# A change to a kernel

A Trainium2 kernel in raw Bass for eight cores. Each change is traced through the code before it is run; then its result is given, and at the end why.

## The inputs

From the reference program:

~~~python
kernel_name = 'mk_seq_preln_d1_jaxref_1024_893905'
def setup_inputs(seed: int = 0):
    np.random.seed(seed)
    _w = jnp.asarray
    def _L0_attn_setup():
        import jax, jax.numpy as jnp
        import numpy as np
        DIM = 1024
        EXPAND = 2
        INNER = DIM * EXPAND
        B = 4
        S = 2048
        EPS = 1e-06
        def _linear_params(key, fan_in, fan_out):
            kw, kb = jax.random.split(key)
            bound = 1.0 / np.sqrt(fan_in)
            w = jax.random.uniform(kw, (fan_out, fan_in), jnp.float32, -bound, bound)
            b = jax.random.uniform(kb, (fan_out,), jnp.float32, -bound, bound)
            return (w, b)
        key = jax.random.key(seed)
        ks = jax.random.split(key, 8)
        x = jax.random.normal(ks[0], (B, S, DIM), jnp.float32)
        in_w, in_b = _linear_params(ks[1], DIM, INNER)
        gate_w, gate_b = _linear_params(ks[2], DIM, INNER)
        b_w, b_b = _linear_params(ks[3], INNER, INNER)
        c_w, c_b = _linear_params(ks[4], INNER, INNER)
        d_w, d_b = _linear_params(ks[5], INNER, INNER)
        out_w, out_b = _linear_params(ks[6], INNER, DIM)
        a_log = jnp.zeros((INNER,), jnp.float32)
        norm_w = jnp.ones((DIM,), jnp.float32)
        return {'x': x, 'norm_w': norm_w, 'in_w': in_w, 'in_b': in_b, 'gate_w': gate_w, 'gate_b': gate_b, 'b_w': b_w, 'b_b': b_b, 'c_w': c_w, 'c_b': c_b, 'd_w': d_w, 'd_b': d_b, 'out_w': out_w, 'out_b': out_b, 'a_log': a_log}
    _L0_attn_in = _L0_attn_setup()
    def _L0_ffn_setup():
        import jax, jax.numpy as jnp
        import numpy as np
        DIM = 1024
        HIDDEN = 3072
        SCALE = 1.0 / 127.0
        def _dequant(w_int, dtype):
            return w_int.astype(dtype) * jnp.asarray(SCALE, dtype)
        key = jax.random.key(seed)
        k_x, k_g, k_u, k_d = jax.random.split(key, 4)
        x = jax.random.normal(k_x, (4, 2048, DIM), dtype=jnp.float32)
        w_gate = jax.random.randint(k_g, (HIDDEN, DIM), -127, 128, dtype=jnp.int32)
        w_up = jax.random.randint(k_u, (HIDDEN, DIM), -127, 128, dtype=jnp.int32)
        w_down = jax.random.randint(k_d, (DIM, HIDDEN), -127, 128, dtype=jnp.int32)
        return {'x': x, 'w_gate': w_gate, 'w_up': w_up, 'w_down': w_down}
    _L0_ffn_in = _L0_ffn_setup()
    _d = {
        "L0_attn_x": _L0_attn_in["x"],
        "L0_attn_norm_w": _L0_attn_in["norm_w"],
        "L0_attn_in_w": _L0_attn_in["in_w"],
        "L0_attn_in_b": _L0_attn_in["in_b"],
        "L0_attn_gate_w": _L0_attn_in["gate_w"],
        "L0_attn_gate_b": _L0_attn_in["gate_b"],
        "L0_attn_b_w": _L0_attn_in["b_w"],
        "L0_attn_b_b": _L0_attn_in["b_b"],
        "L0_attn_c_w": _L0_attn_in["c_w"],
        "L0_attn_c_b": _L0_attn_in["c_b"],
        "L0_attn_d_w": _L0_attn_in["d_w"],
        "L0_attn_d_b": _L0_attn_in["d_b"],
        "L0_attn_out_w": _L0_attn_in["out_w"],
        "L0_attn_out_b": _L0_attn_in["out_b"],
        "L0_attn_a_log": _L0_attn_in["a_log"],
        "L0_ffn_w_gate": _L0_ffn_in["w_gate"],
        "L0_ffn_w_up": _L0_ffn_in["w_up"],
        "L0_ffn_w_down": _L0_ffn_in["w_down"],
    }
    _x0 = _d["L0_attn_x"]
    _d["L0_attn_x"] = jax.random.normal(jax.random.fold_in(jax.random.key(seed), 1), (8, 4096, 1024), dtype=_x0.dtype)
    del _x0
    return _d
~~~

## The kernel

This version passes the check below. Parts that the changes do not touch are left out, as marked.

~~~python
import contextlib
import numpy as np
import concourse.bass as bass
import concourse.mybir as mybir
from concourse.bass_utils import run_bass_kernel_spmd
F32 = mybir.dt.float32
BF16 = mybir.dt.bfloat16
I32 = mybir.dt.int32
AF = mybir.ActivationFunctionType
ALU = mybir.AluOpType
P = 128
DM = 1024
INNER = 2048
HID = 3072
DK = DM // P
IK = INNER // P
HK = HID // P
L = 512
FFS = 1.0 / 127.0
EPS_LN = 1e-5
EPS_RMS = 1e-6
# ... lines 22 to 32 stand in the diff
    toks = NC * L
    nc = bass.Bass("TRN2", target_bir_lowering=False)
    d_x = nc.dram_tensor("x", [DM, toks], F32, kind="ExternalInput").ap()
    d_y = nc.dram_tensor("y", [DM, toks], F32, kind="ExternalOutput").ap()
    d_bias = nc.dram_tensor("bias", [P, 96], F32, kind="ExternalInput").ap()
    d_nw = nc.dram_tensor("nw", [P, DK], F32, kind="ExternalInput").ap()
    d_ob = nc.dram_tensor("ob", [P, DK], F32, kind="ExternalInput").ap()
    dw_d1 = nc.dram_tensor("dw_d1", [IK // 2, P, 2 * 4 * P], F32, kind="ExternalInput").ap()
    dw_d = nc.dram_tensor("dw_d", [IK - 4, P, UNIT], F32, kind="ExternalInput").ap()
    dw_ok = nc.dram_tensor("dw_ok", [IK // 2, P, 2 * DM], F32, kind="ExternalInput").ap()
    dw_o = nc.dram_tensor("dw_o", [DK, P, UNIT], F32, kind="ExternalInput").ap()
    dw_a = nc.dram_tensor("dw_a", [16, P, UNIT], F32, kind="ExternalInput").ap()
    dw_b = nc.dram_tensor("dw_b", [32, P, UNIT], F32, kind="ExternalInput").ap()
# ... lines 46 to 52 stand in the diff
    with contextlib.ExitStack() as ctx:
        e = ctx.enter_context
        def sb(name, shape, dt=F32):
            return e(nc.sbuf_tensor(name, shape, dt))
        def sem(name):
            return e(nc.semaphore(name))
        s_bias = sb("s_bias", [P, 96])
        s_a = sb("s_a", [P, IK])
        s_h = sb("s_h", [P, IK])
        s_nw = sb("s_nw", [P, DK])
# ... lines 63 to 66 left out
        s_x = sb("s_x", [P, 3, DK, L])
        s_xn = sb("s_xn", [P, 2, DK, L], BF16)
        s_u = sb("s_u", [P, 2 * IK * L], BF16)
        s_y = sb("s_y", [P, 2 * IK * L], BF16)
        s_mean = sb("s_mean", [P, L])
        s_r = sb("s_r", [P, L])
        s_rr = sb("s_rr", [P, L])
        s_t = sb("s_t", [P, L])
        s_sum = sb("s_sum", [P, L])
        s_sqs = sb("s_sqs", [P, L])
# ... lines 77 to 83 stand in the diff
        pb = [e(nc.psum_tensor(f"pb{i}", [P, 512], F32)) for i in range(8)]
        u_v = s_u[:].rearrange("p (s k t) -> p s k t", s=2, k=IK)
        y_v = s_y[:].rearrange("p (s k t) -> p s k t", s=2, k=IK)
# ... lines 87 to 92 stand in the diff
        m_x = [sem(f"m_x{f}") for f in range(DK)]
# ... lines 94 to 99 stand in the diff
        m_w = [sem(f"m_w{i}") for i in range(NS)]
        m_cf = [sem(f"m_cf{i}") for i in range(6)]
        m_cn = [sem(f"m_cn{i}") for i in range(3)]
        m_so = sem("m_so")
        p_fold = sem("p_fold")
# ... lines 105 to 110 stand in the diff
        p_st = sem("p_st")
        v_init = sem("v_init")
# ... lines 113 to 115 left out
        v_fd = sem("v_fd")
# ... lines 117 to 121 left out
        v_sr1 = sem("v_sr1")
        v_xn = sem("v_xn")
# ... lines 124 to 129 stand in the diff
        v_sub2 = sem("v_sub2")
        v_xn2 = sem("v_xn2")
# ... lines 132 to 137 left out
        a_sh = sem("a_sh")
        a_hi = sem("a_hi")
        a_r = sem("a_r")
# ... lines 141 to 167 stand in the diff
            return c if c < 2 else 4 * (c // 2) + c % 2
        def norm_2(c):
            return 4 * (c // 2) + 2 + c % 2
        def cast_val(n):
            return 16 * (n // NS + (1 if n % NS >= 4 else 0))
        def pe_program(t):
            def wait_bank(n, i):
                n -= 3
                if n < 0:
                    return
                if n < FOLD_G:
                    t.wait_ge(a_fold, 2 * n + i + 1)
                    return
# ... lines 181 to 192 stand in the diff
                        t.wait_ge(v_x2, 8 * c + 2 * (r - 24) + i + 1)
            def wait_unit(n):
                if n < CAST_U:
                    t.wait_ge(m_d[n % NS], cast_val(n))
                else:
                    first = CAST_U + (n - CAST_U) % NS
                    t.wait_ge(m_w[n % NS], 16 * ((n - first) // NS + 1))
            def stats(q):
                t.wait_ge(v_lo, 2 * q + 2)
                if q >= 1:
                    t.wait_ge(v_mo, 4 * q)
# ... lines 204 to 209 stand in the diff
                    for i in range(8):
                        mm = t.matmul(pb[i][:], d1_v[:, k, P * (i // 2):P * (i // 2) + P],
                                      o_v[:, k, 512 * (i % 2):512 * (i % 2) + 512],
                                      start=k == 0, stop=k == IK - 1)
                        if k == IK - 1:
                            mm.then_inc(p_fold, 1)
            for it in range(4, IK):
                wait_unit(it)
                for h in range(2):
                    wait_bank(it, h)
                    for k in range(IK):
                        mm = t.matmul(bank(it, h)[:], s_w[:, it % NS, k], o_v[:, k, 512 * h:512 * h + 512],
                                      start=k == 0, stop=k == IK - 1)
                    mm.then_inc(p_fold, 1)
# ... lines 224 to 229 left out
                elif it == 14:
                    t.wait_ge(v_mo, 8)
                    t.wait_ge(v_ob, 1)
                    for j in range(DK):
                        for k in range(IK):
                            mm = t.matmul(pb[7][:, 2 * j:2 * j + 2], o_v[:, k, P * j:P * j + P], s_db[:, k],
                                          start=k == 0, stop=k == IK - 1)
                    mm.then_inc(p_ob, 1)
            for p in range(NP):
                for j in range(IK):
                    n = unit_a(p, j)
                    wait_unit(n)
                    for s in range(2):
                        c, b = 2 * p + s, pair_a(p, j, s)
                        for i in range(2):
                            wait_bank(b, i)
                            for k in range(DK):
                                if j == 0 and i == 0:
                                    t.wait_ge(v_xn, 8 * c + k + 1)
# ... lines 249 to 267 stand in the diff
                        b, i = pair_o(c, j), j % 2
# ... lines 269 to 271 left out
                        for k in range(IK):
                            t.matmul(bank(b, i)[:], s_w[:, n % NS, k], u_v[:, s, k],
                                     start=k == 0, stop=False)
# ... lines 275 to 281 stand in the diff
                        mm.then_inc(p_o, 1)
                        if s == 1 and j == 1:
                            stats(norm_2(c - 1))
                for s in range(2):
                    c = 2 * p + s
                    for jh in range(HK):
                        n, b = unit_f(c, jh), pair_f(c, jh)
                        wait_unit(n)
                        for i in range(2):
                            wait_bank(b, i)
                            for k in range(DK):
                                if jh == 0 and i == 0:
                                    t.wait_ge(v_xn2, 8 * c + k + 1)
                                mm = t.matmul(bank(b, i)[:], s_w[:, n % NS, 8 * i + k], s_xn[:, s, k],
                                              start=k == 0, stop=k == DK - 1)
                            mm.then_inc(p_f, 1)
# ... lines 298 to 301 left out
                    for j in range(DK):
                        b, i = pair_n(c, j), j % 2
                        wait_bank(b, i)
                        for k in range(HK):
# ... lines 306 to 311 left out
                            mm = t.matmul(bank(b, i)[:], s_w[:, n % NS, tile % 16], h_v[:, k],
# ... lines 313 to 316 left out
        def dve_program(v):
# ... lines 318 to 326 left out
            def add_sum(q, x, f):
                if f == 0:
                    return
                if f == 1:
# ... lines 331 to 333 left out
                    v.tensor_add(s_sum[:], x[:, 0], x[:, 1]).then_inc(v_s, 1)
                else:
                    v.wait_ge(v_s, 7 * q + f - 1)
                    v.tensor_add(s_sum[:], s_sum[:], x[:, f]).then_inc(v_s, 1)
            def add_sq(q, f):
# ... lines 339 to 341 left out
                if f == 1:
                    v.tensor_add(s_sqs[:], s_sq[:, 0], s_sq[:, 1]).then_inc(v_q, 1)
                else:
                    v.wait_ge(v_q, 7 * q + f - 1)
                    v.tensor_add(s_sqs[:], s_sqs[:], s_sq[:, f % 2]).then_inc(v_q, 1)
            def low_parts(q):
                if q >= 1:
# ... lines 349 to 355 stand in the diff
            def moments(q):
                last_apply(q)
                v.wait_ge(p_st, 2 * q + 1)
                v.tensor_scalar(s_mean[:], pb[6][:], 1.0 / DM, None, ALU.mult).then_inc(v_mo, 1)
                v.wait_ge(p_st, 2 * q + 2)
                v.tensor_scalar(s_t[:], pb[7][:], 1.0 / DM, None, ALU.mult).then_inc(v_mo, 1)
                v.wait_ge(v_mo, 4 * q + 1)
                v.scalar_tensor_tensor(s_rr[:], s_mean[:], -1.0, s_mean[:], ALU.mult,
                                       ALU.mult).then_inc(v_mo, 1)
                v.wait_ge(v_mo, 4 * q + 3)
                v.scalar_tensor_tensor(s_rr[:], s_t[:], EPS_LN, s_rr[:], ALU.add,
                                       ALU.add).then_inc(v_mo, 1)
            def rms_argument(c):
                v.wait_ge(a_rm, 3 * c + 1)
                v.tensor_scalar(s_rr[:], s_rr[:], -EPS_LN, 1.0 + EPS_RMS, ALU.mult,
                                ALU.add).then_inc(v_ra, 1)
            def apply_1(c, f):
                x, sr = s_x[:, c % 3], s_sr[:, f % 2]
                if f >= 2:
                    v.wait_ge(v_w, 8 * c + f - 1)
# ... lines 376 to 381 left out
                v.tensor_sub(sr, x[:, f], s_mean[:]).then_inc(v_sub1, 1)
                v.wait_ge(v_sub1, 8 * c + f + 1)
                v.tensor_mul(sr, sr, s_r[:]).then_inc(v_sr1, 1)
                v.wait_ge(v_sr1, 8 * c + f + 1)
                v.scalar_tensor_tensor(s_xn[:, c % 2, f], sr, s_nw[:, f:f + 1], s_rr[:],
                                       ALU.mult, ALU.mult).then_inc(v_xn, 1)
                v.tensor_add(x[:, f], x[:, f], sr).then_inc(v_w, 1)
            def apply_2(c, f):
                x, sr = s_x[:, c % 3], s_sr[:, f % 2]
                if f >= 2:
                    v.wait_ge(v_xn2, 8 * c + f - 1)
                elif f == 0:
                    last_apply(norm_2(c))
                    v.wait_ge(a_r, 2 * norm_2(c) + 2)
                    v.wait_ge(p_a, 64 * (c // 2) + 64)
# ... lines 397 to 402 stand in the diff
                v.wait_ge(m, 16)
            v.wait_ge(a_db, 1)
            v.tensor_sub(s_db[:, :, 1], s_bias[:, 64:80], s_db[:, :, 0]).then_inc(v_ob, 1)
            for c in range(2):
                for f in range(DK):
                    v.wait_ge(m_xs[c][f], 16)
                    add_sum(c, s_x[:, c], f)
# ... lines 410 to 421 left out
            v.tensor_copy(s_obt[:], pb[7][:, 0:2 * DK]).then_inc(v_ob, 1)
# ... lines 423 to 427 left out
            for p in range(NP):
                for j in range(IK):
                    for s in range(2):
                        m, b = 32 * p + 2 * j + s, pair_a(p, j, s)
                        v.wait_ge(p_a, 2 * m + 1)
# ... lines 433 to 462 stand in the diff
                    v.wait_ge(v_w, 8 * c + 8)
                    for j in range(DK):
                        b = pair_o(c, j)
                        v.wait_ge(p_o, 8 * c + j + 1)
                        v.scalar_tensor_tensor(x[:, j], bank(b, j % 2)[:], s_ob[:, j:j + 1], x[:, j],
                                               ALU.add, ALU.add).then_inc(v_x1, 1)
# ... lines 469 to 471 left out
                        if j >= 1:
                            v.wait_ge(v_x1, 8 * c + j + 1)
# ... lines 474 to 535 left out
        def act_program(s_):
            def square(q, x, f):
                if f >= 2:
                    s_.wait_ge(v_q, 7 * q + max(1, f - 2))
                elif q >= 1:
                    s_.wait_ge(v_q, 7 * q)
                s_.activation(s_sq[:, f % 2], x[:, f], AF.Square).then_inc(a_sq, 1)
            def high_parts(q):
                if q >= 1:
# ... lines 545 to 553 stand in the diff
            def inv_std(q):
                s_.wait_ge(v_mo, 4 * q + 4)
                s_.activation(s_t[:], s_rr[:], AF.Ln).then_inc(a_r, 1)
                s_.wait_ge(a_r, 2 * q + 1)
                s_.activation(s_r[:], s_t[:], AF.Exp, scale=-0.5).then_inc(a_r, 1)
# ... lines 559 to 568 left out
            s_.activation(s_a[:], s_bias[:, 80:96], AF.Sigmoid, scale=-1.0).then_inc(a_a, 1)
            s_.activation(s_db[:, :, 0], s_bias[:, 64:80], AF.Identity).then_inc(a_db, 1)
# ... lines 571 to 594 left out
            for p in range(NP):
                for j in range(IK):
                    for s in range(2):
                        m, b = 32 * p + 2 * j + s, pair_a(p, j, s)
                        s_.wait_ge(p_a, 2 * m + 2)
                        if j >= 1:
                            s_.wait_ge(v_u, m - 1)
                        elif p >= 1:
# ... lines 603 to 618 stand in the diff
                    for j in range(DK):
                        if s == 1 and j == 0:
                            high_parts(q - 1)
                        s_.wait_ge(v_x1, 8 * c + j + 1)
                        square(q, s_x[:, c % 3], j)
                        if s == 1 and j == 1:
                            inv_std(q - 1)
                for s in range(2):
                    c = 2 * p + s
                    for jh in range(HK):
# ... lines 629 to 632 left out
                        else:
                            s_.wait_ge(v_scan, 32 * p + 32)
# ... lines 635 to 647 left out
                        elif p + 1 < NP:
# ... lines 649 to 654 left out
                            elif jh == 21:
# ... lines 656 to 660 left out
        def wait_free(q, n):
            n -= NS
            if n < FOLD_U:
                q.wait_ge(p_fold, max(8, 2 * n + 2))
# ... lines 665 to 679 stand in the diff
                    q.wait_ge(p_n, 8 * c + (16 * (r - 24) + 15) // HK + 1)
        def pool_program(g):
            def load(n, src):
                if n >= NS:
                    wait_free(g, n)
                g.dma_start(s_w[:, n % NS].rearrange("p k j -> p (k j)"),
                            src).then_inc(m_d[n % NS], 16)
            def cast(i):
                if i < 16:
                    g.dma_start(cw_f[i], dw_f[i]).then_inc(m_cf[i // 4], 16)
                elif i < 24:
                    g.dma_start(cw_o[2 * (i - 16) + 1], dw_o[i - 16]).then_inc(m_co[(i - 16) // 4], 16)
                elif i < 32:
# ... lines 693 to 698 stand in the diff
                            dw_ok[k0 // 2, :, DM * i:DM * (i + nk)]).then_inc(m, 16)
                g.dma_start(d1_v[:, k0:k0 + nk].rearrange("p k i -> p (k i)"),
                            dw_d1[k0 // 2, :, 4 * P * i:4 * P * (i + nk)]).then_inc(m, 16)
            for it in range(4, IK):
                load(it, dw_d[it - 4])
            for j in range(16):
                load(unit_a(0, j), dw_a[j])
# ... lines 706 to 714 stand in the diff
                g.wait_ge(p_o, i + 1)
# ... lines 716 to 719 left out
            for c in range(NC - 1):
                for j in range(DK):
                    g.wait_ge(v_x2, 8 * c + j + 1)
                    if c >= 1:
# ... lines 724 to 730 stand in the diff
                        g.dma_start(s_x[:, c % 3, f],
                                    d_x[P * f:P * f + P, (c + 3) * L:(c + 4) * L]).then_inc(m_x[f], 16)
            for j in range(DK):
                g.wait_ge(m_y[j], 16 * (NC - 1))
        def sp_program(q):
            def load(n, src):
                wait_free(q, n)
                q.dma_start(s_w[:, n % NS].rearrange("p k j -> p (k j)"),
                            src).then_inc(m_w[n % NS], 16)
            def save(n, dst):
                q.wait_ge(m_d[n % NS], cast_val(n))
                q.dma_start(dst, s_w[:, n % NS].rearrange("p k j -> p (k j)")
                            ).then_inc(m_wb[n % NS], 16)
            for m, (dst, src) in zip(m_const, ((s_bias, d_bias), (s_nw, d_nw), (s_ob, d_ob))):
                q.dma_start(dst[:], src).then_inc(m, 16)
            for c in range(2):
                q.wait_ge(m_f[(5, 8)[c]], 32)
                for f in range(DK):
                    q.dma_start(s_x[:, c, f], d_x[P * f:P * f + P, c * L:c * L + L]
                                ).then_inc(m_xs[c][f], 16)
            cw_od = cw_o.rearrange("(m i) p k -> i p m k", i=2)[0]
            for j in range(16):
                if j == 9:
                    q.wait_ge(a_fold, 32)
# ... lines 755 to 768 stand in the diff
                        q.wait_ge(m_so, 16)
                    for j in range(16):
                        if c == 0 and j % 8 == 0:
                            q.wait_ge(m_co[j // 8], 64)
                        load(unit_o(c, j // 2, j % 2), cw_o[j])
# ... lines 774 to 784 left out
            for j in range(DK):
                q.wait_ge(v_x2, 8 * c + j + 1)
                q.dma_start(d_y[P * j:P * j + P, c * L:c * L + L],
                            s_x[:, c % 3, j]).then_inc(m_ye[j], 16)
# ... lines 789 to 807 left out
def _prep_host(inputs):
# ... lines 809 to 824 left out
    out = dict(
# ... lines 826 to 832 left out
        dw_b=asc(np.stack([units(w("b_w")), units(w("c_w"))], axis=1).reshape(32, P, UNIT)),
# ... lines 834 to 857 left out
~~~

## The check

Each version is built for the chip and then run in the instruction-level simulator with its race detector on. The run must end, and the outputs must be finite and agree with the reference within bounds. A version can fail by a data race, a semaphore race, a deadlock, NaN or inf, wrong values, a read of memory that it has not written, or a refusal by the build. The simulator fills memory that was never written with NaN and refuses most reads of bytes that still belong to an earlier tile.

## Change 1, to the kernel above

~~~diff
--- before.py
+++ after.py
@@ -22,11 +22,15 @@
 UNIT = 16 * P
 NS = 11
 FOLD_U = IK
-PAIR_U = 16 + 32 + 2 * (16 + 24 + 12)
+REST_U = 2 * (16 + 24 + 12)
+PAIR_U = 16 + 32 + REST_U
+PAIR_S = 16 + 56 + REST_U
+QW = 8 * P
+ROWS = tuple(i // 2 + 8 * (i % 2) for i in range(IK))
 CAST_U = FOLD_U + 16 + 32
 SLICES = ((0, 1), (1, 1)) + tuple((k, 2) for k in range(2, IK, 2))
 FOLD_G = 16
-PAIR_G = 128
+PAIR_G = 129
 def build_nc(n_chunks=8):
     NC = n_chunks
     NP = NC // 2
@@ -46,7 +50,7 @@
     dw_f = nc.dram_tensor("dw_f", [24, P, UNIT], I32, kind="ExternalInput").ap()
     dw_n = nc.dram_tensor("dw_n", [12, P, UNIT], I32, kind="ExternalInput").ap()
     cw_a = nc.dram_tensor("cw_a", [16, P, UNIT], BF16, kind="Internal").ap()
-    cw_b = nc.dram_tensor("cw_b", [32, P, UNIT], BF16, kind="Internal").ap()
+    cw_s = nc.dram_tensor("cw_s", [8, P, 14 * QW], BF16, kind="Internal").ap()
     cw_f = nc.dram_tensor("cw_f", [24, P, UNIT], BF16, kind="Internal").ap()
     cw_n = nc.dram_tensor("cw_n", [12, P, UNIT], BF16, kind="Internal").ap()
     cw_o = nc.dram_tensor("cw_o", [16, P, UNIT], BF16, kind="Internal").ap()
@@ -77,7 +81,7 @@
         s_sq = sb("s_sq", [P, 2, L])
         s_sr = sb("s_sr", [P, 2, L])
         s_hl = sb("s_hl", [P, 2, L], BF16)
-        s_sh = sb("s_sh", [P // 2, 2, L])
+        s_sh = sb("s_sh", [P, 2, L])
         s_hs = sb("s_hs", [P, 2, L])
         s_gb = sb("s_gb", [P, 2, L])
         s_w = sb("s_w", [P, NS, 16, P], BF16)
@@ -87,6 +91,21 @@
         h_v = s_u[:, 0:HK * L].rearrange("p (k t) -> p k t", k=HK)
         o_v = s_u[:].rearrange("p (k m) -> p k m", k=IK)
         d1_v = s_w[:, 0:4].rearrange("p u k j -> p (u k j)").rearrange("p (k i) -> p k i", k=IK)
+        xn_k = [s_xn[:, i // 8, i % 8] for i in range(16)]
+        sq_b = s_sq[:].rearrange("p i t -> p (i t)").bitcast(BF16).rearrange("p (i t) -> p i t", i=4)
+        sh_b = s_sh[:].rearrange("p i t -> p (i t)").bitcast(BF16).rearrange("p (i t) -> p i t", i=4)
+        def x_b(i):
+            return s_x[:, i].rearrange("p f t -> p (f t)").bitcast(BF16)
+        def usum(p, x, k):
+            if x < 4:
+                i = 8 * (x - 2) + k
+                return x_b((2 * p + 2) % 3)[:, L * i:L * i + L]
+            if x == 4:
+                return (sq_b if k < 4 else sh_b)[:, k % 4]
+            return xn_k[8 * (x - 5) + k]
+        wsum = [s_xn[:].rearrange("p s k t -> p (s k t)")[:, 0:5 * QW], x_b(2)[:, 0:5 * QW]]
+        t_bc = [[s_gb[:, 0], s_gb[:, 1]], [s_sum[:], s_sqs[:]]]
+        t_hs = [[s_hs[:, 0], s_hs[:, 1]], [s_sr[:, 0], s_sr[:, 1]]]
         od_v = s_y[:].rearrange("p (m k j) -> p m k j", m=DK, k=IK)
         m_const = [sem(f"m_const{i}") for i in range(3)]
         m_xs = [[sem(f"m_xs{c}{f}") for f in range(DK)] for c in range(2)]
@@ -94,6 +113,7 @@
         m_y = [sem(f"m_y{f}") for f in range(DK)]
         m_f = [sem(f"m_f{i}") for i in range(len(SLICES))]
         m_co = [sem(f"m_co{i}") for i in range(2)]
+        m_ws = [sem(f"m_ws{i}") for i in range(2)]
         m_ye = [sem(f"m_ye{f}") for f in range(DK)]
         m_d = [sem(f"m_d{i}") for i in range(NS)]
         m_wb = [sem(f"m_wb{i}") for i in range(NS)]
@@ -105,6 +125,7 @@
         p_ob = sem("p_ob")
         p_a = sem("p_a")
         p_b = sem("p_b")
+        p_s = sem("p_s")
         p_o = sem("p_o")
         p_f = sem("p_f")
         p_n = sem("p_n")
@@ -124,6 +145,16 @@
         v_w = sem("v_w")
         v_u = sem("v_u")
         v_scan = sem("v_scan")
+        v_ws = sem("v_ws")
+        v_us = sem("v_us")
+        v_c12 = sem("v_c12")
+        v_m1c22 = sem("v_m1c22")
+        v_m3c22 = sem("v_m3c22")
+        v_c22 = sem("v_c22")
+        v_m7c11 = sem("v_m7c11")
+        v_m1c11 = sem("v_m1c11")
+        v_c11 = sem("v_c11")
+        v_c21 = sem("v_c21")
         v_hc = sem("v_hc")
         v_y = sem("v_y")
         v_x1 = sem("v_x1")
@@ -141,27 +172,40 @@
         a_rm = sem("a_rm")
         a_sig = sem("a_sig")
         a_b = sem("a_b")
+        a_m5 = sem("a_m5")
+        a_m2 = sem("a_m2")
+        g_y = sem("g_y")
         a_silu = sem("a_silu")
+        def base(p):
+            return FOLD_U + (PAIR_U + PAIR_S * (p - 1) if p else 0)
+        def rest(p):
+            return base(p) + (PAIR_S if p else PAIR_U) - REST_U
+        def product_bank(g, x):
+            return pb[(7 * (g % 16) + x) % 8]
         def unit_a(p, j):
-            return FOLD_U + PAIR_U * p + j
-        def unit_b(p, j, i):
-            return FOLD_U + PAIR_U * p + 16 + 2 * j + i
+            return base(p) + j
+        def unit_b(pos, i):
+            return base(0) + 16 + 2 * pos + i
+        def unit_s(p, j, q):
+            return base(p) + 16 + 7 * j + q
         def unit_o(c, j, i):
-            return FOLD_U + PAIR_U * (c // 2) + 48 + 16 * (c % 2) + 2 * j + i
+            return rest(c // 2) + 16 * (c % 2) + 2 * j + i
         def unit_f(c, jh):
-            return FOLD_U + PAIR_U * (c // 2) + 80 + 36 * (c % 2) + jh
+            return rest(c // 2) + 32 + 36 * (c % 2) + jh
         def unit_n(c, i):
-            return FOLD_U + PAIR_U * (c // 2) + 80 + 36 * (c % 2) + 24 + i
+            return rest(c // 2) + 32 + 36 * (c % 2) + 24 + i
+        def group(p, j, i):
+            return 16 * (p - 1) + 2 * j + i
         def pair_a(p, j, s):
             return FOLD_G + PAIR_G * p + 2 * j + s
-        def pair_b(p, j, s):
-            return FOLD_G + PAIR_G * p + 32 + 2 * j + s
+        def pair_b(pos, s):
+            return FOLD_G + 32 + 2 * pos + s
         def pair_o(c, j):
-            return FOLD_G + PAIR_G * (c // 2) + 64 + 4 * (c % 2) + j // 2
+            return FOLD_G + PAIR_G * (c // 2) + 65 + 4 * (c % 2) + j // 2
         def pair_f(c, jh):
-            return FOLD_G + PAIR_G * (c // 2) + 72 + 28 * (c % 2) + jh
+            return FOLD_G + PAIR_G * (c // 2) + 73 + 28 * (c % 2) + jh
         def pair_n(c, j):
-            return FOLD_G + PAIR_G * (c // 2) + 96 + 28 * (c % 2) + j // 2
+            return FOLD_G + PAIR_G * (c // 2) + 97 + 28 * (c % 2) + j // 2
         def bank(n, i):
             return pb[2 * (n % 3) + i]
         def norm_1(c):
@@ -181,12 +225,23 @@
                 p, r = divmod(n - FOLD_G, PAIR_G)
                 if r < 32:
                     t.wait_ge(v_u, 32 * p + r + 1)
-                elif r < 64:
-                    t.wait_ge(v_y if i else a_b, 32 * p + r - 32 + 1)
-                elif r < 72:
-                    t.wait_ge(v_x1, 16 * p + 2 * (r - 64) + i + 1)
-                else:
-                    c, r = 2 * p + (r - 72) // 28, (r - 72) % 28
+                elif r < 65:
+                    if p == 0:
+                        r = {62: 62, 63: 63, 64: 61}.get(r, r)
+                        t.wait_ge(v_y if i else a_b, r - 32 + 1)
+                    elif r == 62:
+                        if i:
+                            t.wait_ge(a_m5, group(p, 7, 1) + 1)
+                        else:
+                            t.wait_ge(v_c21, group(p, 7, 0) + 1)
+                    elif r == 63:
+                        t.wait_ge(v_m3c22 if i else a_m2, group(p, 7, 1) + 1)
+                    else:
+                        t.wait_ge(v_m7c11 if i else v_m1c11, group(p, 7, 1) + 1)
+                elif r < 73:
+                    t.wait_ge(v_x1, 16 * p + 2 * (r - 65) + i + 1)
+                else:
+                    c, r = 2 * p + (r - 73) // 28, (r - 73) % 28
                     if r < 24:
                         t.wait_ge(v_hf if i else a_silu, 24 * c + r + 1)
                     else:
@@ -204,6 +259,28 @@
                 for i in range(2):
                     t.matmul(pb[6 + i][:], s_ones[:], s_hl[:, i], start=True,
                              stop=True).then_inc(p_st, 1)
+            def block_bc(p, j, i):
+                g = group(p, j, i)
+                free = (a_m5, a_m2, v_m3c22, v_m1c11, v_m7c11, v_c22, v_c21)
+                def product(x, rhs):
+                    h = 7 * i + x
+                    n = unit_s(p, j, h // 2)
+                    if h % 2 == 0 or x == 0:
+                        wait_unit(n)
+                    if x >= 1 and 2 * j + i >= 1:
+                        t.wait_ge(free[x - 1], g)
+                    elif x == 0 and 2 * j + i >= 2:
+                        t.wait_ge(free[6], g - 1)
+                    for k in range(8):
+                        if j == 0 and i == 0 and x >= 2:
+                            t.wait_ge(v_us, 40 * (p - 1) + (24 if x < 5 else 8 * x - 16 + k + 1))
+                        mm = t.matmul(product_bank(g, x)[:], s_w[:, n % NS, 8 * (h % 2) + k], rhs[k],
+                                      start=k == 0, stop=k == 7)
+                    mm.then_inc(p_s, 1)
+                product(0, [u_v[:, 1, 8 + k] for k in range(8)])
+                product(1, [u_v[:, 0, k] for k in range(8)])
+                for x in range(2, 7):
+                    product(x, [usum(p, x, k) for k in range(8)])
             for (k0, nk), m in zip(SLICES, m_f):
                 t.wait_ge(m, 32)
                 for k in range(k0, k0 + nk):
@@ -249,19 +326,25 @@
                                 mm = t.matmul(bank(b, i)[:], s_w[:, n % NS, 8 * i + k], s_xn[:, s, k],
                                               start=k == 0, stop=k == DK - 1)
                             mm.then_inc(p_a, 1)
-                for j in range(IK):
-                    for i in range(2):
-                        n = unit_b(p, j, i)
-                        wait_unit(n)
-                        for s in range(2):
-                            b = pair_b(p, j, s)
-                            wait_bank(b, i)
-                            if j == 0 and i == 0:
-                                t.wait_ge(v_u, 32 * p + 31 + s)
-                            for k in range(IK):
-                                mm = t.matmul(bank(b, i)[:], s_w[:, n % NS, k], u_v[:, s, k],
-                                              start=k == 0, stop=k == IK - 1)
-                            mm.then_inc(p_b, 1)
+                if p == 0:
+                    for pos in range(IK):
+                        for i in range(2):
+                            n = unit_b(pos, i)
+                            wait_unit(n)
+                            for s in range(2):
+                                b = pair_b(pos, s)
+                                wait_bank(b, i)
+                                if pos == 0 and i == 0:
+                                    t.wait_ge(v_u, 31 + s)
+                                for k in range(IK):
+                                    mm = t.matmul(bank(b, i)[:], s_w[:, n % NS, k], u_v[:, s, k],
+                                                  start=k == 0, stop=k == IK - 1)
+                                mm.then_inc(p_b, 1)
+                else:
+                    t.wait_ge(v_u, 32 * p + 32)
+                    for j in range(8):
+                        for i in range(2):
+                            block_bc(p, j, i)
                 for s in range(2):
                     c = 2 * p + s
                     for j in range(DK):
@@ -275,7 +358,10 @@
                         n = unit_o(c, j, 1)
                         wait_unit(n)
                         if j == 0:
-                            t.wait_ge(v_y, 32 * p + 31 + s)
+                            if p == 0:
+                                t.wait_ge(v_y, 31 + s)
+                            else:
+                                t.wait_ge(g_y, 32 * p)
                         for k in range(IK):
                             mm = t.matmul(bank(b, i)[:], s_w[:, n % NS, k], y_v[:, s, k],
                                           start=False, stop=k == IK - 1)
@@ -349,7 +435,7 @@
                     v.wait_ge(p_st, 2 * q)
                 for i, total in ((0, s_sum), (1, s_sqs)):
                     v.wait_ge(a_sh, 2 * q + i + 1)
-                    v.tensor_add(total[0:64], total[0:64], s_sh[:, i]).then_inc(v_fd, 1)
+                    v.tensor_add(total[0:64], total[0:64], s_sh[0:64, i]).then_inc(v_fd, 1)
                 for i, total in ((0, s_sum), (1, s_sqs)):
                     v.wait_ge(a_hi, 2 * q + i + 1)
                     v.tensor_sub(s_hl[64:128, i], total[0:64], s_hl[0:64, i]).then_inc(v_lo, 1)
@@ -397,6 +483,105 @@
                 v.tensor_sub(sr, x[:, f], s_mean[:]).then_inc(v_sub2, 1)
                 v.wait_ge(v_sub2, 8 * c + f + 1)
                 v.tensor_mul(s_xn[:, c % 2, f], sr, s_r[:]).then_inc(v_xn2, 1)
+            def scan(m, row, b, hs):
+                v.tensor_tensor_scan(hs, s_a[:, row:row + 1].broadcast_to((P, L)), b,
+                                     s_h[:, row:row + 1], ALU.mult, ALU.add).then_inc(v_scan, 1)
+                v.wait_ge(v_scan, m + 1)
+                v.tensor_copy(s_h[:, row:row + 1], hs[:, L - 1:L]).then_inc(v_hc, 1)
+            def w_sums(j, i):
+                g = 2 * j + i
+                out = wsum[g % 2]
+                w = []
+                for pos in (2 * j, 2 * j + 1):
+                    n = unit_b(pos, i)
+                    v.wait_ge(m_d[n % NS], cast_val(n))
+                    for h in range(2):
+                        w.append(s_w[:, n % NS, 8 * h:8 * h + 8].rearrange("p k j -> p (k j)"))
+                w11, w12, w21, w22 = w
+                if g >= 2:
+                    v.wait_ge(m_ws[g % 2], 32 * (g // 2))
+                v.tensor_add(out[:, 0:QW], w11, w12).then_inc(v_ws, 1)
+                v.tensor_add(out[:, QW:2 * QW], w21, w22).then_inc(v_ws, 1)
+                v.tensor_add(out[:, 2 * QW:3 * QW], w11, w22).then_inc(v_ws, 1)
+                v.tensor_sub(out[:, 3 * QW:4 * QW], w12, w22).then_inc(v_ws, 1)
+                v.tensor_sub(out[:, 4 * QW:5 * QW], w21, w11).then_inc(v_ws, 1)
+            def first_bc():
+                for pos in range(IK):
+                    row = ROWS[pos]
+                    for s in range(2):
+                        m = 2 * pos + s
+                        if m >= 2:
+                            v.wait_ge(v_y, m - 1)
+                        if s == 1:
+                            v.wait_ge(v_hc, m)
+                        v.wait_ge(a_b, m + 1)
+                        scan(m, row, s_gb[:, s], s_hs[:, s])
+                    w_sums(pos // 2, pos % 2)
+                    for s in range(2):
+                        m, b = 2 * pos + s, pair_b(pos, s)
+                        v.wait_ge(p_b, 4 * pos + 3 + s)
+                        v.scalar_tensor_tensor(y_v[:, s, row], bank(b, 1)[:], s_bias[:, 48 + row:49 + row],
+                                               s_hs[:, s], ALU.add, ALU.mult).then_inc(v_y, 1)
+            def u_sum(p, x, k):
+                u11, u12, u21, u22 = u_v[:, 0, k], u_v[:, 1, k], u_v[:, 0, 8 + k], u_v[:, 1, 8 + k]
+                out = usum(p, x, k)
+                if x == 2:
+                    v.tensor_sub(out, u12, u22).then_inc(v_us, 1)
+                elif x == 3:
+                    v.tensor_add(out, u11, u22).then_inc(v_us, 1)
+                elif x == 4:
+                    v.tensor_add(out, u21, u22).then_inc(v_us, 1)
+                elif x == 5:
+                    v.tensor_add(out, u11, u12).then_inc(v_us, 1)
+                else:
+                    v.tensor_sub(out, u21, u11).then_inc(v_us, 1)
+            def block(p, j, i):
+                g = group(p, j, i)
+                m5, m2, m3, m1, m7, m6, m4 = (product_bank(g, x) for x in range(7))
+                lo = s_bias[:, 32 + 16 * i + j:33 + 16 * i + j]
+                hi = s_bias[:, 40 + 16 * i + j:41 + 16 * i + j]
+                (c11, c12), (c21, c22) = t_bc
+                v.wait_ge(p_s, 7 * g + 3)
+                v.wait_ge(a_m5, g + 1)
+                v.scalar_tensor_tensor(c12, m3[:], lo, s_mean[:], ALU.add, ALU.add).then_inc(v_c12, 1)
+                if j == 0 and i == 0:
+                    for k in range(8):
+                        u_sum(p, 6, k)
+                v.wait_ge(p_s, 7 * g + 4)
+                v.wait_ge(a_m2, g + 1)
+                v.scalar_tensor_tensor(c22, m1[:], hi, s_r[:], ALU.add, ALU.subtract).then_inc(v_m1c22, 1)
+                v.wait_ge(v_m1c22, g + 1)
+                v.tensor_add(c22, m3[:], c22).then_inc(v_m3c22, 1)
+                v.wait_ge(p_s, 7 * g + 5)
+                v.scalar_tensor_tensor(c11, m7[:], lo, s_mean[:], ALU.add, ALU.subtract).then_inc(v_m7c11, 1)
+                v.wait_ge(v_m7c11, g + 1)
+                v.tensor_add(c11, m1[:], c11).then_inc(v_m1c11, 1)
+                v.wait_ge(p_s, 7 * g + 6)
+                v.wait_ge(v_m3c22, g + 1)
+                v.tensor_add(c22, m6[:], c22).then_inc(v_c22, 1)
+                v.wait_ge(p_s, 7 * g + 7)
+                v.wait_ge(v_m1c11, g + 1)
+                v.tensor_add(c11, m4[:], c11).then_inc(v_c11, 1)
+                v.scalar_tensor_tensor(c21, m4[:], hi, s_r[:], ALU.add, ALU.add).then_inc(v_c21, 1)
+            def bc(p):
+                v.wait_ge(p_a, 64 * p + 64)
+                v.wait_ge(v_w, 16 * p + 16)
+                for k in range(8):
+                    u_sum(p, 5, k)
+                for j in range(8):
+                    y0 = 32 * p + 4 * j
+                    if p >= 2 or j >= 1:
+                        v.wait_ge(g_y, y0 - 32)
+                    block(p, j, 0)
+                    g = group(p, j, 0)
+                    for m, (done, r, s) in enumerate(((v_c11, 0, 0), (v_c12, 0, 1),
+                                                      (v_c21, 1, 0), (v_c22, 1, 1))):
+                        if s == 1:
+                            v.wait_ge(v_hc, y0 + m)
+                        v.wait_ge(done, g + 1)
+                        scan(y0 + m, j + 8 * r, t_bc[r][s], t_hs[r][s])
+                    v.wait_ge(v_hc, y0 + 4)
+                    block(p, j, 1)
             v.memset(s_ones[:], 1.0).then_inc(v_init, 1)
             v.memset(s_h[:], 0.0).then_inc(v_init, 1)
             for m in m_const:
@@ -433,30 +618,21 @@
                         v.wait_ge(a_sig, m + 1)
                         v.scalar_tensor_tensor(u_v[:, s, j], bank(b, 0)[:], s_bias[:, j:j + 1],
                                                s_gb[:, s], ALU.add, ALU.mult).then_inc(v_u, 1)
+                    if p >= 1 and j >= 8:
+                        if j == 8:
+                            for m in m_y:
+                                v.wait_ge(m, 32 * p)
+                        v.wait_ge(v_u, 32 * p + 2 * j + 2)
+                        for x in (2, 3, 4):
+                            u_sum(p, x, j - 8)
                 if p == 0:
                     v.wait_ge(a_a, 1)
                     v.wait_ge(v_init, 2)
                     v.wait_ge(m_so, 16)
-                for j in range(IK):
-                    for s in range(2):
-                        m = 32 * p + 2 * j + s
-                        if m >= 2:
-                            v.wait_ge(v_y, m - 1)
-                        if j == 0 and s == 0 and p >= 1:
-                            v.wait_ge(v_hc, m)
-                        elif s == 1:
-                            v.wait_ge(v_hc, m)
-                        v.wait_ge(a_b, m + 1)
-                        v.tensor_tensor_scan(s_hs[:, s], s_a[:, j:j + 1].broadcast_to((P, L)),
-                                             s_gb[:, s], s_h[:, j:j + 1],
-                                             ALU.mult, ALU.add).then_inc(v_scan, 1)
-                        v.wait_ge(v_scan, m + 1)
-                        v.tensor_copy(s_h[:, j:j + 1], s_hs[:, s, L - 1:L]).then_inc(v_hc, 1)
-                    for s in range(2):
-                        m, b = 32 * p + 2 * j + s, pair_b(p, j, s)
-                        v.wait_ge(p_b, 64 * p + 4 * j + 3 + s)
-                        v.scalar_tensor_tensor(y_v[:, s, j], bank(b, 1)[:], s_bias[:, 48 + j:49 + j],
-                                               s_hs[:, s], ALU.add, ALU.mult).then_inc(v_y, 1)
+                    v.wait_ge(p_a, 64)
+                    first_bc()
+                else:
+                    bc(p)
                 for s in range(2):
                     c = 2 * p + s
                     x, q = s_x[:, c % 3], norm_2(c)
@@ -545,9 +721,9 @@
                     s_.wait_ge(p_st, 2 * q)
                     s_.wait_ge(v_fd, 2 * q)
                 s_.wait_ge(v_s, 7 * q + 7)
-                s_.activation(s_sh[:, 0], s_sum[64:128], AF.Identity).then_inc(a_sh, 1)
+                s_.activation(s_sh[0:64, 0], s_sum[64:128], AF.Identity).then_inc(a_sh, 1)
                 s_.wait_ge(v_q, 7 * q + 7)
-                s_.activation(s_sh[:, 1], s_sqs[64:128], AF.Identity).then_inc(a_sh, 1)
+                s_.activation(s_sh[0:64, 1], s_sqs[64:128], AF.Identity).then_inc(a_sh, 1)
                 for i, total in ((0, s_sum), (1, s_sqs)):
                     s_.wait_ge(v_fd, 2 * q + i + 1)
                     s_.activation(s_hl[0:64, i], total[0:64], AF.Identity).then_inc(a_hi, 1)
@@ -603,16 +779,30 @@
                             s_.wait_ge(v_hf, 48 * p)
                         s_.activation(s_gb[:, s], bank(b, 1)[:], AF.Sigmoid,
                                       bias=s_bias[:, 16 + j:17 + j]).then_inc(a_sig, 1)
-                for j in range(IK):
-                    for s in range(2):
-                        m, b = 32 * p + 2 * j + s, pair_b(p, j, s)
-                        s_.wait_ge(p_b, 64 * p + 4 * j + 1 + s)
-                        if j >= 1:
-                            s_.wait_ge(v_scan, m - 1)
-                        else:
-                            s_.wait_ge(v_u, 32 * p + 31 + s)
-                        s_.activation(s_gb[:, s], bank(b, 0)[:], AF.Identity,
-                                      bias=s_bias[:, 32 + j:33 + j]).then_inc(a_b, 1)
+                if p == 0:
+                    for pos in range(IK):
+                        row = ROWS[pos]
+                        for s in range(2):
+                            m, b = 2 * pos + s, pair_b(pos, s)
+                            s_.wait_ge(p_b, 4 * pos + 1 + s)
+                            if pos >= 1:
+                                s_.wait_ge(v_scan, m - 1)
+                            else:
+                                s_.wait_ge(v_u, 31 + s)
+                            s_.activation(s_gb[:, s], bank(b, 0)[:], AF.Identity,
+                                          bias=s_bias[:, 32 + row:33 + row]).then_inc(a_b, 1)
+                else:
+                    for j in range(8):
+                        for i in range(2):
+                            g = group(p, j, i)
+                            s_.wait_ge(p_s, 7 * g + 1)
+                            if g >= 1:
+                                s_.wait_ge(v_m7c11, g)
+                            s_.activation(s_mean[:], product_bank(g, 0)[:], AF.Identity).then_inc(a_m5, 1)
+                            s_.wait_ge(p_s, 7 * g + 2)
+                            if g >= 1:
+                                s_.wait_ge(v_c21, g)
+                            s_.activation(s_r[:], product_bank(g, 1)[:], AF.Identity).then_inc(a_m2, 1)
                 for s in range(2):
                     c = 2 * p + s
                     q = norm_2(c)
@@ -665,15 +855,21 @@
                 return
             if n < CAST_U:
                 q.wait_ge(m_wb[n % NS], 16 * ((n - FOLD_U - (n - FOLD_U) % NS) // NS + 1))
-            p, r = divmod(n - FOLD_U, PAIR_U)
+            p = 0 if n < base(1) else 1 + (n - base(1)) // PAIR_S
+            r = n - base(p)
             if r < 16:
                 q.wait_ge(p_a, 64 * p + 4 * r + 4)
-            elif r < 48:
-                q.wait_ge(p_b, 64 * p + 2 * (r - 16) + 2)
-            elif r < 80:
-                q.wait_ge(p_o, 16 * p + (r - 48) // 2 + 1)
+            elif n < rest(p):
+                if p == 0:
+                    q.wait_ge(p_b, 2 * (r - 16) + 2)
+                    q.wait_ge(v_ws, 10 * ((r - 16) // 4) + 5 * (r % 2) + 5)
+                else:
+                    q.wait_ge(p_s, 112 * (p - 1) + 2 * (r - 16) + 2)
+            elif n < rest(p) + 32:
+                q.wait_ge(p_o, 16 * p + (n - rest(p)) // 2 + 1)
             else:
-                c, r = 2 * p + (r - 80) // 36, (r - 80) % 36
+                r = n - rest(p) - 32
+                c, r = 2 * p + r // 36, r % 36
                 if r < 24:
                     q.wait_ge(p_f, 48 * c + 2 * r + 2)
                 else:
@@ -693,6 +889,13 @@
                     g.dma_start(cw_f[i - 8], dw_f[i - 8]).then_inc(m_cf[(i - 8) // 4], 16)
                 else:
                     g.dma_start(cw_n[i - 32], dw_n[i - 32]).then_inc(m_cn[(i - 32) // 4], 16)
+            def multiply(p):
+                for j in range(8):
+                    y0 = 32 * (p - 1) + 4 * j
+                    done = group(p, j, 1) + 1
+                    for m, r, s in ((v_c12, 0, 1), (v_c22, 1, 1), (v_c11, 0, 0), (v_c21, 1, 0)):
+                        g.wait_ge(m, done)
+                        g.tensor_mul(y_v[:, s, j + 8 * r], t_bc[r][s], t_hs[r][s]).then_inc(g_y, 1)
             for (k0, nk), m in zip(SLICES, m_f):
                 i = k0 % 2
                 g.dma_start(o_v[:, k0:k0 + nk].rearrange("p k m -> p (k m)"),
@@ -706,9 +909,10 @@
                 if j % 2 == 1:
                     cast(j // 2)
             for j in range(32):
-                load(unit_b(0, j // 2, j % 2), dw_b[j])
+                load(unit_b(j // 2, j % 2), dw_b[2 * ROWS[j // 2] + j % 2])
                 if j % 2 == 1:
                     cast(8 + j // 2)
+            g.wait_ge(m_ws[1], 32 * 8)
             for f in range(DK):
                 g.dma_start(s_x[:, 2, f], d_x[P * f:P * f + P, 2 * L:3 * L]).then_inc(m_x[f], 16)
             for i in range(12):
@@ -724,7 +928,11 @@
                         g.wait_ge(m_y[j], 16 * c)
                     g.dma_start(d_y[P * j:P * j + P, c * L:c * L + L],
                                 s_x[:, c % 3, j]).then_inc(m_y[j], 16)
+                if c % 2 == 1:
+                    multiply((c + 1) // 2)
                 if c + 3 < NC:
+                    if c % 2 == 1:
+                        g.wait_ge(p_s, 112 * ((c + 1) // 2))
                     for f in range(DK):
                         g.wait_ge(m_y[f], 16 * (c + 1))
                         g.wait_ge(m_x[f], 16 * (c + 1))
@@ -755,14 +963,35 @@
                     q.dma_start(cw_od, od_v.rearrange("p m k j -> p m (k j)")
                                 ).then_inc(m_so, 16)
                 save(unit_a(0, j), cw_a[j])
-            for j in range(32):
-                save(unit_b(0, j // 2, j % 2), cw_b[j])
+            def save_sums(j, i):
+                g = 2 * j + i
+                q.wait_ge(v_ws, 5 * g + 5)
+                h = 7 * i * QW
+                q.dma_start(cw_s[j, :, h:h + 2 * QW], wsum[g % 2][:, 0:2 * QW]).then_inc(m_ws[g % 2], 16)
+                q.dma_start(cw_s[j, :, h + 3 * QW:h + 6 * QW],
+                            wsum[g % 2][:, 2 * QW:5 * QW]).then_inc(m_ws[g % 2], 16)
+            for j in range(9):
+                if j < 8:
+                    for pos in (2 * j, 2 * j + 1):
+                        for i in range(2):
+                            n, h = unit_b(pos, i), (7 * i + (2, 6)[pos % 2]) * QW
+                            q.wait_ge(m_d[n % NS], cast_val(n))
+                            q.dma_start(cw_s[j, :, h:h + QW],
+                                        s_w[:, n % NS, 8 * (pos % 2):8 * (pos % 2) + 8].rearrange(
+                                            "p k j -> p (k j)")).then_inc(m_wb[n % NS], 16)
+                if j >= 1:
+                    for i in range(2):
+                        save_sums(j - 1, i)
             for p in range(NP):
                 if p >= 1:
                     for j in range(16):
                         load(unit_a(p, j), cw_a[j])
-                    for j in range(32):
-                        load(unit_b(p, j // 2, j % 2), cw_b[j])
+                    if p == 1:
+                        for m in m_ws:
+                            q.wait_ge(m, 32 * 8)
+                    for j in range(8):
+                        for i in range(7):
+                            load(unit_s(p, j, i), cw_s[j, :, UNIT * i:UNIT * i + UNIT])
                 for s in range(2):
                     c = 2 * p + s
                     if c == 0:
~~~

### Trace

1. The hunks, in order.
- Constants: pair unit counts, `PAIR_G = 129`, `QW = 1024`, `ROWS`.
- DRAM `cw_b` becomes `cw_s`. `s_sh` grows to 128 partitions, at the same bytes per partition.
- New views: `wsum` over `s_xn` and `s_x[:, 2]`; `usum` over `s_x`, `s_sq`/`s_sh` and `s_xn`; `t_bc` and `t_hs` over `s_gb`, `s_sum`, `s_sqs`, `s_hs`, `s_sr`.
- New semaphores: `m_ws`, `p_s`, `v_ws`, `v_us`, the `v_c..`/`v_m..` set, `a_m5`, `a_m2`, `g_y`.
- Unit and pair indices are rebuilt, as is `wait_bank`.
- PE gains `block_bc`; DVE gains `w_sums`, `u_sum`, `block`, `bc`; ACT evacuates m5 and m2; Pool gains `multiply`; SP saves quarters and sums.

2. Is the seven-product algebra right? With weight blocks W and inputs U, x=0 is (W11+W12)U22, x=1 (W21+W22)U11, x=2 W11(U12-U22), x=3 (W11+W22)(U11+U22), x=4 (W12-W22)(U21+U22), x=5 (W21-W11)(U11+U12), x=6 W22(U21-U11). The columns of `cw_s` match: sums go to 0,1 and 3..5, and quarters to `(2, 6)[pos % 2]`, W11 from the even position's first half and W22 from the odd one's second half. `ROWS` gives j and j+8. DVE forms c12=m3+m5, c22=m1-m2+m3+m6, c11=m7-m5+m1+m4, c21=m4+m2, with lo/hi biases at 32/40 for i=0 and 48/56 for i=1. The values are right. Each DVE instruction has one PSUM tensor.

3. PSUM banks: `(7*(g%16)+x)%8`. For x>=1 the bank's previous user is product x-1 of group g-1, and `free[x-1]` at g is its last reader: m3 by `v_m3c22`, m1 by `v_m1c11`, m4 by `v_c21` after c11. For x=0 it is product 6 of group g-2, closed by `v_c21` at g-1. A pair's first group follows `t.wait_ge(v_u, 32 * p + 32)`. At the end, index 104 is bank 0 (m4 of group 14) and 105..109 are banks 1..5 (m5, m2, m3, m1, m7). The cases r=62,63,64 name exactly those. For p=0, pair 81 takes banks 0,1, and 82 and 83 follow; 64 is remapped to 61, the last holder of banks 4,5. No collision is found.

4. Counts. `p_s` gains 14 per j, 112 per pair; unit index q ends with product 2q+1, so `2 * (r - 16) + 2` fits. `v_us`: 24 for x=2..4, then 25..32 and 33..40. The x=6 sums are made after c12, which needs only products 0..2, so PE can reach that point. `v_ws` for unit r: `10*((r-16)//4)+5*(r%2)+5` equals 5g+5.

5. Can pair 0 lock up? `w_sums` at g=2j needs `m_ws` from sums of block j-1, which SP issues after block j's quarters. Those need units through 4j+3, hence slots of units through 4j-8, in block j-2, whose `v_ws` and `p_b` come earlier. So there is no cycle. First trip g=0, 1: no wait on `m_ws`. Last: g=14 waits `m_ws[0]` at 224, and g=15 waits `m_ws[1]` at 224.

6. Are quarters in `cw_s` written before pair 1 reads them? SP loads units 64..74 after `m_wb` of units 53..63, which covers all eleven slots. Sums: `q.wait_ge(m, 32 * 8)` on both semaphores at p=1. DRAM is ordered.

7. Pair p>=1 scratch. `x_b((2p+2)%3)` is the buffer of chunk 2p-1; DVE waits `m_y` at 32p first, and Pool reloads it only after `p_s` 112p. `s_xn` as x=5 and x=6 follows `p_a` 64p+64, and the final block waits for all seven products before DVE can return to `apply_2`. `t_bc` is overwritten by `block(p, j, 0)` after `g_y` y0-32, and by `block(p, j, 1)` after `v_hc` y0+4. Pool's multiplications start on `v_c..` counts from the second block, which DVE issued after the scans completed. PE's `g_y` wait at 32p closes the later users. `s_mean` and `s_r` are guarded by `v_m7c11` and `v_c21`.

8. Pair 0's scratch: who releases `wsum`? `wsum[1]` is `s_x[:, 2]`; before loading chunk 2 Pool executes `g.wait_ge(m_ws[1], 32 * 8)`. That half closes. `wsum[0]` is the first 5120 bf16 elements of `s_xn`: all of half 0 plus k=0,1 of half 1. Its last user is g=14, with two SP DMAs reading it and raising `m_ws[0]` to 256.

9. The next writer of those bytes is `apply_2(0, f)` with `v.tensor_mul(s_xn[:, c % 2, f], sr, s_r[:])`. Its printed waits are `last_apply`, `a_r`, `p_a` at 64 (met before `first_bc`), `v_sub2` and `v_xn2`. None concerns `m_ws[0]`. The semaphore is new, so left-out unchanged lines cannot wait on it. DVE's last wait on `m_ws[0]` is 224, at g=14 itself, which covers g=12 only. SP's wait for 256 comes at p=1, after pair 1's `unit_a` loads are issued.

10. Could another chain order it? `apply_2(0)` follows `v_x1`, `p_o` and SP's `unit_o` loads, issued after the g=14 DMAs. The first eleven of those loads wait in `wait_free` on `p_b`, `v_ws` and `m_wb`, the later ones on `p_o`; `v_ws` shows DVE's sums are written, not that the DMA has read them, and `m_wb` belongs to the quarter DMAs. Pool's `m_ws[1]` concerns g=15. Only position in SP's queue remains. The Trainium skill's DMA page says completion is not FIFO per issuing engine and names the completion semaphore as the author's ordering. It does also say that within one queue of one SDMA engine a later completed descriptor implies earlier reads ended. All these transfers span 128 partitions, so that physical argument may hold, but no semaphore expresses it.

11. Weighing. The algebra, banks, counts and slot recycling close. The one open access is the reuse of `s_xn` after the g=14 save: a DMA read against a DVE write with no wait on the final `m_ws[0]`. In time the gap is long, so wrong values are unlikely; a detector that asks for a semaphore would report a data race on every schedule. If queue order counts, the version passes. The forecast is a data race on `wsum[0]`, with real doubt.

Verdict before the run: it fails with a data race (chance of passing: 42 in 100).

### Result

The version passed the check.

## Why change 1 passed

A near version deadlocked:

~~~text
DeadlockException: Deadlock detected!
simulate(): machine quiescent with 5 timeline(s) still parked — deadlock:
  Core 0: DVE is stuck at I-19430 (EventSemaphore, just before kernel.py:546): g_y (Sem252) is 64 and must be >= 68. Everything found on this core that adds to it has run; PL I-22855 (TensorTensor, kernel.py:898) is the last in program order.
  Core 0: ACT is stuck at I-22006 (EventSemaphore, just before kernel.py:801): v_m7c11 (Sem229) is 34 and must be >= 35. DVE I-19440 (TensorScalarPtr, kernel.py:556) would add 1, but comes 10 instructions after I-19430, where DVE is stuck; 13 more instructions would add to it.
[cut]
~~~

From that version to this one:

~~~diff
--- before.py
+++ after.py
@@ -929,7 +929,8 @@
                     g.dma_start(d_y[P * j:P * j + P, c * L:c * L + L],
                                 s_x[:, c % 3, j]).then_inc(m_y[j], 16)
+                if c % 2 == 1:
+                    multiply((c + 1) // 2)
                 if c + 3 < NC:
                     if c % 2 == 1:
-                        multiply((c + 1) // 2)
                         g.wait_ge(p_s, 112 * ((c + 1) // 2))
                     for f in range(DK):
~~~

The easiest place to break is the number of times Pool reaches `multiply`. It is the only producer of `g_y`, giving 8 × 4 = 32 per call. With 8 chunks, `for c in range(NC - 1)` runs c = 0 to 6, so `if c % 2 == 1:` calls it at c = 1, 3 and 5, for pairs 1, 2 and 3, and `g_y` ends at 96.

In the near version the call stood under `if c + 3 < NC:`. At c = 5 that is 8 < 8, false, so pair 3 was never multiplied and `g_y` stopped at 64.

DVE in pair 3 passes j = 0 (96 − 32 = 64) and parks at j = 1 on `v.wait_ge(g_y, y0 - 32)`, which needs 100 − 32 = 68. This is the message's "64 and must be >= 68". ACT, at group 35, needs 35 from `v_m7c11`, which holds 34. The deciding rule, from code and message, is that the last pair has no reload of chunk 2p−1's buffer but still needs its multiplication.

The `wsum[0]` reuse is likely accepted because `apply_2(0)` follows `unit_o` loads queued later on SP. The Trainium skill's DMA page says a later completion on one engine's queue means earlier descriptors have finished reading. That the detector uses this rule was not run in isolation.

On a chip. No chip run of this version is shown, and a pass in the simulator leaves that open.

The trace in hindsight. Steps 10 and 11 went wrong; what step 9 says of the waits on `m_ws[0]` holds. Step 10 wrote that "Only position in SP's queue remains", cited the rule that later completion implies earlier reads ended, but then held that "no semaphore expresses it", and step 11 forecast a race because no wait names the final `m_ws[0]`. That forecast took the detector to ignore the order.

The chain is printed, and a semaphore does express it. PE's `wait_unit` on `unit_o`, which waits for the completion of those loads on `m_w`, precedes `stats(norm_2(c - 1))`, and `apply_2` waits on `a_r`, which follows those moments. The save and the loads each span 128 partitions and so use all 16 engines. The hazard is a read before a write, a case the page orders. "Not FIFO per issuing engine" was quoted against it, although the page's example there is a k = 1 DMA after a k = 16 one.

No step counted the calls of `multiply`. Step 7 leaned on "PE's `g_y` wait at 32p closes the later users" without checking that Pool reaches 96 for p = 3. Trying c = 5 would have shown it: the call stands outside `if c + 3 < NC:`. The other counts hold.

To carry over. When a producer is added to a loop beside a conditional reload, run the last trip and compare the total increments with the last wait. For a DMA read before an overwrite, check whether a later DMA on the same queue and the same engines has been waited for.
